# A change to a kernel

A Trainium2 kernel in Tile. Each change is traced through the code before it is run; then its result is given, and at the end why.

## The inputs

The reference program's inputs, by name, type and shape:

~~~text
L0_attn_hidden_states: float32 [4, 512, 1024]
L0_attn_Wq: float32 [1024, 1024]
L0_attn_Wk: float32 [1024, 1024]
L0_attn_Wv: float32 [1024, 1024]
L0_attn_Wo: float32 [1024, 1024]
L0_ffn_weight: float32 [1024, 1024]
L0_ffn_bias: float32 [1024]
L0_ffn_gate_w: float32 [8, 1024]
L0_ffn_in_channel_scale: float32 [8, 1024]
L0_ffn_out_channel_scale: float32 [8, 1024]
~~~

## The kernel

This version passes the check below. Parts that the changes do not touch are left out, as marked.

~~~python
from contextlib import ExitStack
import numpy as np
import concourse.bass as bass
import concourse.tile as tile
from concourse import mybir
from concourse.masks import make_identity
from concourse._compat import with_exitstack
F32 = mybir.dt.float32
F32R = mybir.dt.float32r
AF = mybir.ActivationFunctionType
ALU = mybir.AluOpType
AX = mybir.AxisListType
PE = mybir.EngineType.PE
DVE = mybir.EngineType.DVE
ACT = mybir.EngineType.Activation
PSUM = bass.MemoryType.PSUM
DRAM = bass.MemoryType.DRAM
B, S, E = 4, 512, 1024
H, D = 16, 64
NE = 8
P = 128
NT = B * S
NC = E // P
NPAIR = H // 2
NGRP = NPAIR // 2
TPB = S // P
HALF = 512
TH = S // 2
MASK_VAL = -1000000000.0
EPS = 1e-05
SCALE = 0.125
T_BANKS = [
    [(0, 0, i) for i in range(4)],
    [(1, 0, i) for i in range(4)],
    [(0, 1, 1), (0, 1, 2), (0, 1, 3), (0, 3, 3)],
    [(1, 1, 1), (1, 1, 2), (1, 1, 3), (1, 3, 3)],
    [(0, 2, 2), (0, 2, 3), (1, 2, 2), (1, 2, 3)],
]
def t_place(h, j):
    return [(h, 0), (2 + h, 0), (4, 256 * h), (2 + h, 384)][j]
@with_exitstack
# ... lines 42 to 56 left out
):
    nc = tc.nc
    ctx.enter_context(tc.manual_schedule(engines={PE}))
    cp = ctx.enter_context(tc.tile_pool(name="const", bufs=1))
    st = ctx.enter_context(tc.tile_pool(name="stats", bufs=4))
    sgp = ctx.enter_context(tc.tile_pool(name="sign", bufs=1))
    dp = ctx.enter_context(tc.tile_pool(name="spill", bufs=1, space=DRAM))
    ident = cp.tile([P, P], F32, name="ident")
    make_identity(nc, ident)
    mask = cp.tile([P, P], F32, name="mask")
    nc.gpsimd.memset(mask, 0.0)
    nc.gpsimd.affine_select(
        out=mask,
        in_=mask,
        compare_op=ALU.is_ge,
        fill=MASK_VAL,
# ... lines 73 to 76 left out
    eps = cp.tile([P, 1], F32, name="eps")
    nc.gpsimd.memset(eps, EPS)
    warm = cp.tile([P, 1], F32, name="warm")
    nc.scalar.activation(warm, eps, AF.Sqrt)
    gw = cp.tile([P, NC, 32], F32, name="gw")
    nc.gpsimd.memset(gw, 0.0)
    isc = cp.tile([P, E], F32R, name="isc")
    osc = cp.tile([P, E], F32R, name="osc")
    high = cp.tile([P, 8], F32, name="high")
# ... lines 86 to 96 left out
    row_kind = cp.tile([P, 3], F32, name="row_kind")
    xn_d = dp.tile([B, TPB, P, E], F32, name="xn_d")
    at_d = dp.tile([B, TPB, P, E], F32, name="at_d")
    rt_d = dp.tile([B, TPB, 32, P], F32, name="rt_d")
    sg = {n: sgp.tile([P, E], F32R, name=f"sg{n}") for n in range(NC - 1)}
    actx, pctx = ExitStack(), ExitStack()
    xp = ctx.enter_context(tc.tile_pool(name="xn", bufs=2))
    xip = ctx.enter_context(tc.tile_pool(name="xin", bufs=2))
    rtp = ctx.enter_context(tc.tile_pool(name="rt", bufs=2))
    ring = ctx.enter_context(tc.tile_pool(name="ring", bufs=4, space=PSUM))
    def right(*a, **k):
        return actx.enter_context(tc.tile_pool(*a, side="right", **k))
    def left(*a, **k):
        return pctx.enter_context(tc.tile_pool(*a, **k))
    qk = right(name="qkv", bufs=4)
    pp = right(name="probs", bufs=2)
    ptp = right(name="probsT", bufs=1)
    ps_sc = right(name="ps_sc", bufs=2, space=PSUM)
    fp = left(name="forms", bufs=1)
    wp = left(name="w", bufs=3)
    tmp = left(name="tmp", bufs=2)
    tabs = left(name="tables", bufs=1)
    cos_sb = tabs.tile([P, S], F32, name="cos_sb")
    sin_sb = tabs.tile([P, S], F32, name="sin_sb")
    def bank(name):
        return ring.tile([P, S], F32, tag="r", name=name)
    def tp_bank(name):
        return bank(name).rearrange("p (t q) -> p t q", t=TPB)
    X, xin = {}, {}
    X1 = xp.tile([P, TPB, E], F32, tag="X", name="x_0")
    def load_x(b, t):
        if b == 0:
            xt = X1[:, t, :]
        else:
            xt = xip.tile([P, E], F32, tag="x", name=f"x_{b}_{t}")
        nc.sync.dma_start(out=xt, in_=x[(b * TPB + t) * P : (b * TPB + t + 1) * P, :])
        xin[b, t] = xt
    BN, MV = {}, {}
    def half_statistics(b, t, j):
        if j == 0:
            BN[b, t] = st.tile([P, 2, 6], F32, tag="bn", name=f"bn_{b}_{t}")
        tc.keep_in_program_order(
            nc.vector.bn_stats(BN[b, t][:, j, :], xin[b, t][:, j * HALF : (j + 1) * HALF])
        )
    def deviation(b, t):
        stats = BN[b, t]
        mv = st.tile([P, 2], F32, tag="mv", name=f"mv_{b}_{t}")
        nc.vector.bn_aggr(mv, stats)
        std = st.tile([P, 1], F32, tag="std", name=f"std_{b}_{t}")
        nc.scalar.activation(std, mv[:, 1:2], AF.Sqrt, bias=eps)
        MV[b, t] = mv, std
    def normalize(b, t):
        xt = xin[b, t]
        mv, std = MV[b, t]
        rstd = st.tile([P, 1], F32, tag="rstd", name=f"rstd_{b}_{t}")
        nc.vector.reciprocal(rstd, std)
        nc.vector.tensor_scalar(xt, xt, mv[:, 0:1], rstd, op0=ALU.subtract, op1=ALU.mult)
    def layernorm(b, t):
        half_statistics(b, t, 0)
        half_statistics(b, t, 1)
        deviation(b, t)
        normalize(b, t)
    def transpose_x(b, t, g):
        if b not in X:
            X[b] = xp.tile([P, NC, S], F32, tag="X", name=f"X_{b}")
        tp = tp_bank(f"xtp_{b}_{t}_{g}")
        for j in range(4):
            c = 4 * g + j
            nc.tensor.transpose(tp[:, j, :], xin[b, t][:, c * P : (c + 1) * P], ident)
        dst = X[b][:, 4 * g : 4 * g + 4, t * P : (t + 1) * P]
        if (g == 0 and b > 0) or (g == 1 and (b, t) == (0, TPB - 1)):
            nc.vector.tensor_copy(dst, tp)
        else:
            nc.scalar.copy(dst, tp)
        if g == 1:
            nc.sync.dma_start(
                out=xn_d[b, t].rearrange("p (c q) -> p c q", c=NC),
                in_=X[b][:, :, t * P : (t + 1) * P],
            )
    W, Q, K, V = {}, {}, {}, {}
# ... lines 177 to 182 left out
    def load_half_w(key, i):
        if i == 0:
            W[key] = wp.tile([P, 2, NC, P], F32, tag="w", name="w_%d_%d_%d" % key)
        nc.sync.dma_start(
            out=W[key][:, i].rearrange("p c n -> p (c n)"),
            in_=wqk[key[1], key[2]][:, i * E : (i + 1) * E],
        )
    waiting = [(key, i) for key in keys for i in range(2) if key[2] == 2 or i == 0]
    def load_w():
# ... lines 192 to 195 left out
        if m < 2:
            W[key] = wp.tile([P, 2, NC, P], F32, tag="w", name=f"w_{b}_{g}_{m}")
            nc.sync.dma_start(out=W[key].rearrange("p i c n -> p (i c n)"), in_=wqk[g, m])
        else:
            W[key, i] = wp.tile([P, NC, 2 * P], F32, tag="w", name=f"w_{b}_{g}_{m}_{i}")
# ... lines 201 to 203 left out
    SF, TF = {}, {}
    def quarters_w(key):
        if key[2] < 2:
            w = W[key]
            return w[:, 0, :4, :], w[:, 0, 4:, :], w[:, 1, :4, :], w[:, 1, 4:, :]
        w, v = W[key, 0], W[key, 1]
        return w[:, :4, :], w[:, 4:, :], v[:, :4, :], v[:, 4:, :]
    def quarters_x(b):
        t = X[b]
        return t[:, :4, :TH], t[:, :4, TH:], t[:, 4:, :TH], t[:, 4:, TH:]
    def form_w(key, n):
# ... lines 215 to 220 left out
        else:
            cols = 2 * P if n == 3 else P
            f = fp.tile([P, 4 * cols], F32, tag=f"S{n}", name="S%d_%d_%d_%d" % (n, *key))
# ... lines 224 to 232 left out
    def form_x(b, n):
        b11, b12, b21, b22 = quarters_x(b)
        if n > 1:
            f = fp.tile([P, 4, TH], F32, tag=f"T{n}", name=f"T{n}_{b}")
        elif b < B - 1:
            f = sgp.tile([P, 4, TH], F32, tag="last", name=f"T1_{b}")
# ... lines 239 to 248 left out
    def rotary(u, m, c):
        sc = SCALE if m == 0 else 1.0
        rot = qk.tile([P, S], F32, tag=f"rot{m}", name="rot%d_%d_%d_%d" % (m, *u))
        sw = tmp.tile([P, S], F32, tag="sw", name="sw%d_%d_%d_%d" % (m, *u))
        for r in range(0, P, 64):
            nc.scalar.activation(sw[r : r + 32, :], c[r + 32 : r + 64, :], AF.Copy, scale=sc)
            nc.scalar.activation(sw[r + 32 : r + 64, :], c[r : r + 32, :], AF.Copy, scale=sc)
        nc.vector.scalar_tensor_tensor(rot, c, sc, cos_sb, op0=ALU.mult, op1=ALU.mult)
        nc.gpsimd.tensor_tensor(sw, sw, sin_sb, op=ALU.mult)
        nc.gpsimd.tensor_tensor(rot, rot, sw, op=ALU.add)
        (Q, K)[m][u] = rot
    def project_qk(key):
        b, g, m = key
        pos = keys.index(key)
        after = keys[pos + 1] if pos + 1 < len(keys) else None
        a11, a12, a21, a22 = quarters_w(key)
        b11, b12, b21, b22 = quarters_x(b)
        un = "%d_%d_%d" % key
        c = [tmp.tile([P, S], F32, tag="c", name=f"c_{un}_{i}") for i in range(2)]
        def product(ps, wq, xq):
            for k in range(4):
                nc.tensor.matmul(
                    ps, lhsT=wq[:, k, :], rhs=xq[:, k, :], start=(k == 0), stop=(k == 3)
                )
                yield
        def halves(n):
            ps = bank(f"pj_{un}_{n}")
            return ps, ps[:, :TH], ps[:, TH:]
        def part(n):
            return tmp.tile([P, TH], F32, tag=f"part{n}", name=f"part_{un}_{n}", bufs=1)
        def add(out, ps, x):
            nc.vector.tensor_tensor(out, ps, x, op=ALU.add)
        _, p, r = halves(1)
        yield from product(p, a11, b11)
        yield from product(r, a12, b21)
        p1 = tmp.tile([P, S], F32, tag="part1", name=f"part_{un}_1", bufs=1)[:, :TH]
        nc.scalar.copy(p1, p)
        add(c[0][:, :TH], r, p1)
        if turn:
            rotary(*turn.pop(0))
        _, p, r = halves(2)
# ... lines 290 to 301 left out
        if pos:
            ps, p, r = halves(3)
            yield from product(r, SF[key, 1], TF[b, 1])
        else:
            ps, p, r = bank3
        if after:
# ... lines 308 to 311 left out
        p5 = tmp.tile([P, S], F32, tag="part1", name=f"part_{un}_5", bufs=1)[:, :TH]
        nc.scalar.copy(p5, r)
        nc.gpsimd.tensor_tensor(u2, u2, p5, op=ALU.add)
        nc.vector.tensor_tensor(
            c[1].rearrange("p (h n) -> p h n", h=2),
            ps.rearrange("p (h n) -> p h n", h=2),
            u3[:, None, :].to_broadcast((P, 2, TH)),
            op=ALU.add,
        )
        load_w()
        _, p, _ = halves(4)
        yield from product(p, SF[key, 4], b22)
        add(c[0][:, TH:], p, u2)
        if after and after[2] < 2:
            form_w(after, 4)
# ... lines 327 to 329 left out
    def project_v(key):
        b, g, _ = key
        pos = keys.index(key)
        after = keys[pos + 1] if pos + 1 < len(keys) else None
        a11, a12, a21, a22 = quarters_w(key)
        b11, b12, b21, b22 = quarters_x(b)
        un = "%d_%d_%d" % key
        for n in range(2):
            for i in range(2):
                V[b, g + n, i] = qk.tile(
                    [P, TPB, P], F32, tag="v", name=f"v_{b}_{g + n}_{i}", bufs=6
                )
        def product(n, wq, xq):
            ps = bank(f"pj_{un}_{n}").rearrange("p (t c) -> p t c", t=2)
            for j in range(2):
                for k in range(4):
# ... lines 346 to 354 left out
        PS = {}
        def quarter(n, i, h):
            return V[b, g + n, i][:, 2 * h : 2 * h + 2, :]
        def by_group(ps, n):
            return ps[:, :, n * P : (n + 1) * P]
        def part(n):
            p = tmp.tile([P, S], F32, tag="part1", name=f"part_{un}_{n}", bufs=1)
            p = p.rearrange("p (t c) -> p t c", t=2)
            nc.scalar.copy(p, PS[n])
            return p
        def add(out, ps, x):
            for n in range(2):
                nc.vector.tensor_tensor(
                    quarter(n, *out), by_group(PS[ps], n), x(n), op=ALU.add
                )
# ... lines 370 to 402 left out
        if after:
            form_w(after, 4)
    def projections(b):
        for key in keys:
            if key[0] == b:
                yield from (project_v if key[2] == 2 else project_qk)(key)
    turn = []
    PR, PT = {}, {}
    def probs(u, i):
        if i % 2:
            return PR[u, i]
        return PR[u, 0][:, :, P * i // 2 : P * i // 2 + (i + 1) * P]
    def scores(blocks):
        for u, i, ps in blocks:
            for h in range(2):
                r = h * D
                nc.tensor.matmul(
                    ps[:, h, :],
                    lhsT=Q[u][r : r + D, i * P : (i + 1) * P],
                    rhs=K[u][r : r + D, : (i + 1) * P],
                    start=True,
                    stop=True,
                )
        for u, i, ps in blocks:
            un = "%d_%d_%d" % u
            pt = probs(u, i)
            diag = ps[:, :, i * P : (i + 1) * P]
            nc.vector.tensor_tensor(
                diag, diag, mask[:, None, :].to_broadcast((P, 2, P)), op=ALU.add
            )
            nmx = st.tile([P, 2], F32, tag="nmx", name=f"nmx_{un}_{i}")
            nc.vector.tensor_reduce(nmx, ps, AX.X, ALU.max, negate=True)
            ssum = st.tile([P, 2], F32, tag="ssum", name=f"ssum_{un}_{i}")
            for h in range(2):
                nc.scalar.activation(
                    pt[:, h, :],
                    ps[:, h, :],
                    AF.Exp,
                    bias=nmx[:, h : h + 1],
                    accum_out=ssum[:, h : h + 1],
                )
            rs = st.tile([P, 2], F32, tag="rs", name=f"rs_{un}_{i}")
            nc.vector.reciprocal(rs, ssum)
            for h in range(2):
                nc.gpsimd.tensor_scalar(
                    pt[:, h, :], pt[:, h, :], rs[:, h : h + 1], 1.0,
                    op0=ALU.mult, op1=ALU.mult,
                )
    def sc_bank(u, n):
        return ps_sc.tile([P, 2, S], F32, tag="sc", name="sc_%d_%d_%d_%d" % (*u, n))
    def new_probs(u, n, cols, bufs):
        PR[u, n] = pp.tile(
            [P, 2, cols], F32, tag=f"p{n}", name="p%d_%d_%d_%d" % (n, *u), bufs=bufs
        )
    def scores_1(units):
        ps = sc_bank(units[0], 1)
        for u in units:
            new_probs(u, 1, 2 * P, 3)
        scores([(u, 1, ps[:, :, n * TH : (n + 1) * TH]) for n, u in enumerate(units)])
    def scores_3(units):
        for u in units:
            new_probs(u, 3, S, 2)
        scores([(u, 3, sc_bank(u, 3)) for u in units])
    def scores_02(units):
        blocks = []
        for u in units:
            new_probs(u, 0, S, 2)
            ps = sc_bank(u, 0)
            blocks += [(u, 2, ps[:, :, P:]), (u, 0, ps[:, :, :P])]
        scores(blocks)
    def transpose_p(u, n):
        un = "%d_%d_%d" % u
        if u not in PT:
            PT[u] = ptp.tile([P, 5, S], F32, tag="pT", name=f"pT_{un}")
        tp = tp_bank(f"ptp_{un}_{n}")
        for k, (h, j, i) in enumerate(T_BANKS[n]):
            nc.tensor.transpose(tp[:, k, :], probs(u, i)[:, h, j * P : (j + 1) * P], ident)
        dst = PT[u][:, n, :]
        src = tp.rearrange("p j q -> p (j q)")
        if n % 2:
            nc.vector.tensor_copy(dst, src)
        else:
            nc.scalar.copy(dst, src)
    def values(u):
        b, g, i = u
        pr = g + NGRP * i
        pv = bank("pv_%d_%d_%d" % u)
        for j in range(TPB):
            for h in range(2):
                r = h * D
                n, o = t_place(h, j)
                nc.tensor.matmul(
                    pv[r : r + D, j * P :],
                    lhsT=V[u][:, j, r : r + D],
                    rhs=PT[u][:, n, o : o + (TPB - j) * P],
                    start=(j == 0),
                    stop=(j == TPB - 1),
                )
        at = V[u].rearrange("p t c -> p (t c)")
        nc.vector.tensor_copy(at, pv)
        nc.sync.dma_start(
            out=at_d[b].rearrange("t p (c q) -> p t c q", c=NC)[:, :, pr, :],
            in_=at.rearrange("p (t q) -> p t q", t=TPB),
        )
    R = {}
    def router(b, step):
        if step == 0:
            lg = bank(f"lg_{b}")[:, :P]
            for c in range(NC):
                for t in range(TPB):
                    nc.tensor.matmul(
                        lg[32 * t : 32 * t + 32, :],
                        lhsT=gw[:, c, :],
                        rhs=X[b][:, c, t * P : (t + 1) * P],
                        start=(c == 0),
                        stop=(c == NC - 1),
                    )
            R["lg"] = st.tile([P, P], F32, tag="r", name=f"lgs_{b}", bufs=1)
            nc.scalar.copy(R["lg"], lg)
        elif step == 1:
            lt = bank(f"lt_{b}")[:, :P]
            nc.tensor.transpose(lt, R["lg"], ident)
            ltg = lt.rearrange("p (t e) -> p t e", e=32)[:, :, :NE]
            nmx = st.tile([P, TPB], F32, tag="rmx", name=f"rmx_{b}")
            nc.vector.tensor_reduce(nmx, ltg, AX.X, ALU.max)
            ex = st.tile([P, TPB, 32], F32, tag="r", name=f"rex_{b}", bufs=1)
            exv = ex[:, :, :NE]
            nc.vector.tensor_tensor(
                exv, ltg, nmx[:, :, None].to_broadcast((P, TPB, NE)), op=ALU.subtract
            )
            nc.scalar.activation(exv, exv, AF.Exp)
            ssum = st.tile([P, TPB], F32, tag="rsum", name=f"rsum_{b}")
            nc.vector.tensor_reduce(ssum, exv, AX.X, ALU.add)
            rs = st.tile([P, TPB], F32, tag="rrs", name=f"rrs_{b}")
            nc.vector.reciprocal(rs, ssum)
            nc.vector.tensor_tensor(
                exv, exv, rs[:, :, None].to_broadcast((P, TPB, NE)), op=ALU.mult
            )
            hi = st.tile([P, TPB, NE], F32R, tag="rhi", name=f"rhi_{b}", bufs=1)
            nc.vector.tensor_copy(hi, exv)
            hi = hi.bitcast(F32)
            for n in (3, 2):
                nc.vector.tensor_tensor(
                    ex[:, :, n * NE : (n + 1) * NE], exv, hi, op=ALU.subtract
                )
            for n in (1, 0):
                nc.vector.tensor_copy(ex[:, :, n * NE : (n + 1) * NE], hi)
            R["ex"] = ex
        else:
            rt = bank(f"rt_{b}")[:, :P]
            nc.tensor.transpose(rt, R["ex"].rearrange("p t e -> p (t e)"), ident)
            rT = st.tile([P, P], F32, tag="rT", name=f"rT_{b}", bufs=1)
            nc.vector.tensor_copy(rT, rt)
            for t in range(TPB):
                nc.sync.dma_start(out=rt_d[b, t], in_=rT[32 * t : 32 * t + 32, :])
    staged, scales, scales_done = {}, [], []
    def load_sign(n):
        staged[n] = xip.tile([P, E], F32, tag="x", name=f"wb_{n}")
        nc.sync.dma_start(out=staged[n], in_=wb[n // 4, n % 4])
    def load_scales(src):
        v = xip.tile([P, E], F32, tag="x", name="scales")
        nc.sync.dma_start(out=v, in_=src)
        scales.append(v)
    def split_scales(dst):
        v = scales.pop(0)
        h, low, sign = (row_kind[:, n : n + 1] for n in range(3))
        pin = tc.keep_in_program_order
        if not scales_done:
            pin(nc.vector.tensor_reduce(h, high, AX.X, ALU.max))
            pin(nc.vector.tensor_scalar(low, h, -1.0, 1.0, op0=ALU.mult, op1=ALU.add))
            pin(nc.vector.tensor_scalar(sign, h, 2.0, -1.0, op0=ALU.mult, op1=ALU.add))
        scales_done.append(dst)
        pin(nc.vector.tensor_copy(dst, v))
        pin(nc.vector.tensor_scalar(v, v, low, None, op0=ALU.mult))
        pin(
            nc.vector.scalar_tensor_tensor(
                dst, dst.bitcast(F32), sign, v, op0=ALU.mult, op1=ALU.add
            )
        )
    def make_sign(n):
        if n == NC - 1:
            sg[n] = sgp.tile([P, E], F32R, tag="last", name=f"sg{n}")
        for j in range(2):
            cols = slice(j * HALF, (j + 1) * HALF)
            wj, sj = staged[n][:, cols], sg[n][:, cols]
            tc.keep_in_program_order(nc.vector.tensor_scalar(sj, wj, 0.0, None, op0=ALU.is_lt))
            nc.vector.scalar_tensor_tensor(
                sj, wj, 0.0, sj.bitcast(F32), op0=ALU.is_gt, op1=ALU.subtract
            )
    pairs = [(b, t) for b in range(B) for t in range(TPB // 2)]
    XP, RT, HI, LO, Z = {}, {}, {}, {}, {}
    def load_xn(q):
        b, t = pairs[q]
        if q < 2:
            if q == 0:
                XP["first"] = xp.tile([P, 2, 2, NC, P], F32, tag="X", name="xp_01")
            XP[q] = XP["first"][:, q]
        else:
            XP[q] = xsp.tile([P, 2, NC, P], F32, tag="xp", name=f"xp_{q}")
        for i in range(2):
            nc.sync.dma_start(out=XP[q][:, i].rearrange("p c q -> p (c q)"), in_=xn_d[b, t + 2 * i])
        RT[q] = rtp.tile([P, 2, P], F32R, tag="rt", name=f"rt_{q}")
        for j in range(4):
# ... lines 606 to 609 left out
    def score_banks(name):
        both = [ps_sc.tile([P, 2, S], F32, tag="sc", name=f"{name}_{n}") for n in range(2)]
        return [both[n // 2][:, n % 2, :] for n in range(4)]
    def ring_banks(name):
        return [bank(f"{name}_{n}") for n in range(4)]
    def in_scales(q, banks=ring_banks):
        ps = [v.rearrange("p (r i q) -> p r i q", i=2, r=2) for v in banks(f"is_{q}")]
        for r in range(2):
            for j in range(4):
                rows, c = slice(32 * j, 32 * j + 32), 4 * r + j
                nc.tensor.matmul(
                    ps[j][:, r, :, :],
                    lhsT=isc[rows, c * P : (c + 1) * P],
                    rhs=RT[q][rows, :, :],
                    start=True,
                    stop=True,
                )
        by_j = XP[q].rearrange("p i (r j) q -> p i r j q", j=4)
# ... lines 628 to 630 left out
    def split(q, i):
        HI[q, i] = hl.tile([P, NC, P], F32R, tag="hi", name=f"hi_{q}_{i}")
        LO[q, i] = hl.tile([P, NC, P], F32R, tag="lo", name=f"lo_{q}_{i}")
        for c in range(0, NC, 4):
            xs, hi, lo = (v[:, c : c + 4, :] for v in (XP[q][:, i], HI[q, i], LO[q, i]))
            nc.scalar.copy(hi, xs)
            sub = nc.vector.tensor_tensor(lo, xs, hi.bitcast(F32), op=ALU.subtract)
            if q == 0:
                tc.keep_in_program_order(sub)
    z_place = {}
    def out_scales(q, banks=ring_banks):
        ps = banks(f"os_{q}")
        for n in range(4):
            i, k = n // 2, n % 2
            nc.tensor.matmul(
                ps[n],
                lhsT=RT[q][32 * n : 32 * n + 32, i, :],
                rhs=osc[32 * n : 32 * n + 32, k * HALF : (k + 1) * HALF],
                start=True,
                stop=True,
            )
        for n in range(4):
            i, k = n // 2, n % 2
            Z[q, i] = z_place[q % 2][i]
            nc.scalar.copy(Z[q, i][:, k * HALF : (k + 1) * HALF], ps[n])
    def keep_warm(n):
        idle = bank("idle")[:, :P]
        for _ in range(n):
            nc.tensor.transpose(idle, ident, ident)
# ... lines 660 to 666 left out
    waiting.pop(0)
    nc.sync.dma_start(out=gw[:, :, :NE], in_=gate_wT.rearrange("(c p) e -> p c e", p=P))
    load_w()
    load_w()
    nc.sync.dma_start(out=cos_sb, in_=cos)
    nc.sync.dma_start(out=sin_sb, in_=sin)
    fill = projections(0)
    with tc.manual_schedule(engines={DVE, ACT}):
        half_statistics(0, 0, 0)
        half_statistics(0, 0, 1)
        deviation(0, 0)
        for t in range(TPB):
            if t + 1 < TPB:
                half_statistics(0, t + 1, 0)
            else:
                form_w(keys[0], 3)
            normalize(0, t)
            transpose_x(0, t, 0)
            if t + 1 < TPB:
                half_statistics(0, t + 1, 1)
                deviation(0, t + 1)
# ... lines 688 to 694 left out
        form_w(keys[0], 1)
        form_x(0, 1)
        form_x(0, 2)
        form_w(keys[0], 2)
        form_x(0, 4)
        form_w(keys[0], 4)
    def attention_pieces(k, late):
        units = [(*groups[k], i) for i in range(2)]
        w, v = late
        def pt(u):
            return [lambda n=n: transpose_p(u, n) for n in range(5)] if u else []
        def with_values(scores_of, u):
            def both():
                scores_of(units)
                if u:
                    values(u)
            return both
        def wait():
            pass
        pieces = [
            *pt(w),
            with_values(scores_1, w),
            *pt(v),
            with_values(scores_3, v),
            wait,
            lambda: scores_02(units),
            wait,
            wait,
        ]
        return pieces, units
    def interleave(pieces, fill, n_fill):
        done = 0
        for n, piece in enumerate(pieces):
            piece()
            while done * len(pieces) < (n + 1) * n_fill:
                next(fill)
                done += 1
    late = None, None
    for k, (b, g) in enumerate(groups):
        pieces = []
        if k > 0:
            pieces, late = attention_pieces(k - 1, late)
        extra = []
        if g == 0:
            routing = [lambda n=n: router(b, n) for n in range(3)]
            if k == 0:
                nothing = lambda: None
                pieces = [
                    routing[0],
                    lambda: (load_scales(in_scale), load_scales(out_scale)),
                    routing[1],
                    nothing,
                    routing[2],
                    lambda: split_scales(isc),
                    nothing,
                    nothing,
                    nothing,
                ]
            else:
                if b < B - 1:
                    pieces.insert(7, routing[0])
                pieces.insert(10, routing[1])
                pieces.insert(13, routing[2])
        elif g == 1 and b + 1 < B:
            pieces.insert(12, lambda: [load_x(b + 1, t) for t in range(2)])
            if b == 0:
                pieces.insert(1, lambda: split_scales(osc))
        elif g > 1 and b + 1 < B:
            t0 = 2 * (g - 2)
            for t in range(t0, t0 + 2):
                layernorm(b + 1, t)
            extra = [
                lambda t=t, h=h: transpose_x(b + 1, t, h) for t in range(t0, t0 + 2) for h in range(2)
            ]
            if g == 2:
                extra.append(lambda: [load_x(b + 1, t) for t in (2, 3)])
        step = max(1, (len(pieces) + len(extra)) // (len(extra) + 1))
        for n, e in enumerate(extra):
            pieces.insert(min(len(pieces), (n + 1) * step + n), e)
        if len(pieces) > 18:
            pieces.append(lambda: None)
        if k in (5, 9, 12, 13):
            n = {5: 0, 9: 2, 12: 4, 13: 6}[k]
            pieces.insert(8, lambda: make_sign(n + 1))
            pieces.insert(4, lambda: make_sign(n))
            pieces.insert(0, lambda: (load_sign(n), load_sign(n + 1)))
        if b == B - 1:
            if g < 2:
                load_xn(g)
            if g in (1, 2):
                pieces.insert(3, lambda: in_scales(g - 1, score_banks))
            if g == 3:
                z_place[0] = [xip.tile([P, E], F32, tag="x", name=f"z0_{i}") for i in range(2)]
                pieces.insert(3, lambda: out_scales(0, score_banks))
        if k == 11:
            pieces.append(lambda: router(b + 1, 0))
        interleave(pieces, fill, 3 * 7 * 4 if k else 3 * 7 * 4 - 8)
        if g == NGRP - 1:
            for _ in fill:
                pass
            if b + 1 < B:
                for n in (3, 1, 2, 4):
# ... lines 797 to 799 left out
    def pool(side="left", **k):
        return ctx.enter_context(tc.tile_pool(side=side, reuse_waits="tile", **k))
# ... lines 802 to 805 left out
    bias_sb = vec.tile([P, E], F32, name="bias_sb")
    nc.sync.dma_start(out=bias_sb, in_=bias.to_broadcast((P, E)))
    quarter = {}
    for f, k in ((0, 1), (0, 0), (1, 1), (1, 0)):
        w = wop.tile([P, 4, HALF], F32, name=f"wo{f}{k}")
        for n in range(2):
            nc.sync.dma_start(
                out=w[:, 2 * n : 2 * n + 2, :].rearrange("p c n -> p (c n)"), in_=wo[k, 2 * f + n]
            )
# ... lines 815 to 820 left out
    rest = xp.tile([P, 2, 4, HALF], F32, tag="X", name="z1_t4")
    t4 = rest[:, 1]
    z_place[1] = [rest[:, 0, 2 * i : 2 * i + 2, :].rearrange("p c n -> p (c n)") for i in range(2)]
    def sum_wo(n, c):
        out_, x0, x1 = {
            1: (t1, b12, b11),
            2: (t2, b22, t1),
            3: (t3, b22, b12),
            4: (t4, b21, t2),
        }[n]
        tc.keep_in_program_order(
            nc.vector.tensor_tensor(out_[:, c, :], x0[:, c, :], x1[:, c, :], op=ALU.subtract)
        )
    def ffn(q, i, k):
        cols = slice(k * HALF, (k + 1) * HALF)
        acc = bank(f"ff_{q}_{i}_{k}")
        for c in range(NC):
            for part in (HI, LO):
                nc.tensor.matmul(
# ... lines 840 to 842 left out
                    start=(c == 0 and part is HI),
                    stop=(c == NC - 1 and part is LO),
                )
            if c % 2 and c < NC - 1:
                yield
        gate(q, i, k, acc)
        yield
    def gate(q, i, k, acc):
        cols = slice(k * HALF, (k + 1) * HALF)
        z = Z[q, i][:, cols]
        nc.vector.tensor_tensor(z, acc, z, op=ALU.mult)
        nc.gpsimd.tensor_tensor(z, z, bias_sb[:, cols], op=ALU.add)
        if q > 1:
            silu(q, i, k)
    def silu(q, i, k):
        z = Z[q, i][:, k * HALF : (k + 1) * HALF]
        g = work.tile([P, HALF], F32, tag="g", name=f"g_{q}_{i}_{k}")
        nc.scalar.activation(g, z, AF.Sigmoid)
        nc.gpsimd.tensor_tensor(z, z, g, op=ALU.mult)
    def gated(q):
        for i in range(2):
            for k in range(2):
                yield from ffn(q, i, k)
    def load_at(q):
        b, t = pairs[q]
        place = app if q == 1 else ap0
        AP_[q] = place.tile([P, 2, NC, P], F32, tag="ap", name=f"ap_{q}")
        for i in range(2):
            nc.sync.dma_start(out=AP_[q][:, i].rearrange("p c q -> p (c q)"), in_=at_d[b, t + 2 * i])
    AP_, SA, XR = {}, {}, {}
    load_at(0)
    u0, u1 = units = [(*groups[-1], i) for i in range(2)]
    w, v = late
    sums = iter([(n, c) for n in (1, 3) for c in range(4)])
    def dense(gates, n):
        for _ in range(n):
            next(gates)
            if n > 1:
                nxt = next(sums, None)
                if nxt:
                    sum_wo(*nxt)
    for n in range(5):
        transpose_p(w, n)
    split(0, 0)
    scores_1(units)
    split(0, 1)
    values(w)
    gates = gated(0)
    for ns in ((0, 1), (2, 3), (4,)):
        dense(gates, 2)
        for n in ns:
            transpose_p(v, n)
    scores_3(units)
    values(v)
    dense(gates, 6)
    split(1, 0)
    out_scales(1, score_banks)
    dense(gates, 4)
    for _ in gates:
        pass
    split(1, 1)
    scores_02(units)
    gates = gated(1)
    dense(gates, 10)
    for u in units:
        for ns in ((0, 1), (2, 3), (4,)):
            for n in ns:
                transpose_p(u, n)
            dense(gates, 1)
            if u == u1:
                sum_wo(2, ns[0] // 2)
        values(u)
    sum_wo(2, 3)
    for c in range(4):
        sum_wo(4, c)
    for _ in gates:
        pass
    actx.close()
    app = pool(side="right", name="ap", bufs=1)
    xsp = pool(side="right", name="xs", bufs=1)
    work = pool(side="right", name="work", bufs=2)
# ... lines 924 to 926 left out
    def form_a(q, n):
        a11, a12, a21, a22 = (AP_[q][:, i, 4 * f : 4 * f + 4, :] for i in range(2) for f in range(2))
        s = sp.tile([P, 4, P], F32, tag=f"S{n}", name=f"S{n}_{q}")
# ... lines 930 to 937 left out
        if q > 1:
            tc.keep_in_program_order(form)
    TS = {}
    def sign_sum(n):
        if n == 3:
            TS[n] = [sg[4], sg[5]]
        else:
            t = (app if n == 4 else tsp).tile(
                [P, 2, E], F32R, tag="ap" if n == 4 else f"T{n}", name=f"Tsg{n}"
            )
            TS[n] = [t[:, r, :] for r in range(2)]
# ... lines 949 to 958 left out
    PARTS = {}
    def parts(q, *operands):
        tiles = [
            hl.tile([P, NC, P], F32R, tag=tag, name=f"{tag}_{q}_{operands[0][0]}") for tag in ("hi", "lo")
        ]
        for j, (name, xs) in enumerate(operands):
            if name == "S2":
                s1, a11 = xs
                nc.vector.tensor_tensor(a11, s1, a11, op=ALU.subtract)
                xs = a11
            hi, lo = PARTS[q, name] = [v[:, 4 * j : 4 * j + 4, :] for v in tiles]
            nc.scalar.copy(hi, xs)
            nc.vector.tensor_tensor(lo, xs, hi.bitcast(F32), op=ALU.subtract)
    def quarters(q):
        return (XP[q][:, i, 4 * f : 4 * f + 4, :] for i in range(2) for f in range(2))
    def first_parts(q):
        a11, a12, a21, a22 = quarters(q)
        s3 = work.tile([P, HALF], F32, tag="g", name=f"S3_ff_{q}")
        s3 = s3.rearrange("p (c q) -> p c q", c=4)
        nc.vector.tensor_tensor(s3, a11, a21, op=ALU.subtract)
        nc.vector.tensor_tensor(a21, a21, a22, op=ALU.add)
        parts(q, ("a11", a11), ("S2", (a21, a11)))
        return lambda: parts(q, ("a12", a12), ("S3", s3))
    def gated_by_strassen(q):
        a11, a12, a21, a22 = quarters(q)
        signs11, signs21, signs22 = ([sg[n], sg[n + 1]] for n in (0, 2, 6))
        def product(lhs, rhs, name, ps=None):
            first = ps is None
            if first:
                ps = bank(f"ff_{q}_{name}")
            for c in range(4):
                for part in PARTS[q, lhs]:
# ... lines 991 to 999 left out
        def part(n):
            return sp.tile([P, HALF], F32, tag=f"part{n}", name=f"part_ff_{q}_{n}")
        def summed(i, k, ps, u):
            c = work.tile([P, HALF], F32, tag="c", name=f"cf_{q}_{i}_{k}")
            nc.vector.tensor_tensor(c, ps, u, op=ALU.add)
            gate(q, i, k, c)
        one = product("a11", signs11, 1)
        p1 = part(1)
        nc.scalar.copy(p1, one)
        ps = product("S2", TS[2], 6)
        u2 = part(2)
        nc.vector.tensor_tensor(u2, ps, p1, op=ALU.add)
        parts(q, ("S1", a21), ("a22", a22))
        gate(q, 0, 0, product("a12", signs21, 2, one))
        ps = product("S3", TS[3], 7)
        u3 = part(3)
        nc.vector.tensor_tensor(u3, ps, u2, op=ALU.add)
# ... lines 1017 to 1024 left out
    def project_out(q):
        b, t = pairs[q]
        rows = [slice((b * TPB + t + 2 * i) * P, (b * TPB + t + 2 * i + 1) * P) for i in range(2)]
        last = q == len(pairs) - 1
        xr_order = [(0, 0), (1, 0), (1, 1), (0, 1)] if last else [(0, 0), (1, 1), (1, 0), (0, 1)]
        def load_xr():
            i, k = xr_order.pop(0)
            XR[i, k] = work.tile([P, HALF], F32, tag="xr", name=f"xr_{q}_{i}_{k}")
            nc.sync.dma_start(out=XR[i, k], in_=x[rows[i], k * HALF : (k + 1) * HALF])
        load_xr()
        load_xr()
        a11, a12, a21, a22 = (AP_[q][:, i, 4 * f : 4 * f + 4, :] for i in range(2) for f in range(2))
        def product(n, lhs, rhs, ps=None):
            first = ps is None
            if first:
                ps = ps_wo.tile([P, HALF], F32, tag="wo", name=f"wo_{q}_{n}")
# ... lines 1041 to 1050 left out
        def part(n):
            return sp.tile([P, HALF], F32, tag=f"part{n}", name=f"part_{q}_{n}")
        def finish(i, k, ps, u=None):
            z = Z[q, i][:, k * HALF : (k + 1) * HALF]
            if u is not None:
                c = work.tile([P, HALF], F32, tag="c", name=f"c_{q}_{i}_{k}")
                nc.vector.tensor_tensor(c, ps, u, op=ALU.add)
                ps = c
            nc.vector.tensor_tensor(z, ps, z, op=ALU.mult)
            nc.gpsimd.tensor_tensor(z, z, XR[i, k], op=ALU.add)
            if xr_order:
                load_xr()
        def ahead_of(i, k, u):
            cols = slice(k * HALF, (k + 1) * HALF)
            c = work.tile([P, HALF], F32, tag="g", name=f"uz_{i}_{k}")
            nc.gpsimd.tensor_tensor(c, u, Z[q, i][:, cols], op=ALU.mult)
            nc.gpsimd.tensor_tensor(c, c, XR[i, k], op=ALU.add)
            return c
        def finish_last(i, cols, ps, c, queue):
            z = Z[q, i][:, cols]
            nc.vector.tensor_tensor(z, ps, z, op=ALU.mult)
            nc.vector.tensor_tensor(z, z, c, op=ALU.add)
            queue.dma_start(out=out[rows[i], cols], in_=z)
        yield
        one = product(1, a11, b11)
        p1 = part(1)
        nc.scalar.copy(p1, one)
        ps = product(6, SA[q, 2], t2)
        u2 = part(2)
        nc.vector.tensor_tensor(u2, ps, p1, op=ALU.add)
        yield
        finish(0, 0, product(2, a12, b21, one))
        ps = product(7, SA[q, 3], t3)
        u3 = part(3)
        nc.vector.tensor_tensor(u3, ps, u2, op=ALU.add)
# ... lines 1086 to 1097 left out
        ps = product(4, a22, t4)
# ... lines 1099 to 1107 left out
        for n in range(2):
            ps = ps_wo.tile([P, TH], F32, tag="wo", name=f"wo_{q}_3_{n}")
# ... lines 1110 to 1142 left out
        for _ in project_out(q):
# ... lines 1144 to 1153 left out
def _rotary_tables():
    f = np.float32
    inv = (f(1.0) / (f(10000.0) ** (np.arange(0, D, 2, dtype=f) / f(D)))).astype(f)
    ang = (np.arange(S, dtype=f)[None, :] * inv[:, None]).astype(f)
    return np.tile(np.cos(ang), (4, 1)).astype(f), np.tile(np.sin(ang), (4, 1)).astype(f)
def kernel(**inputs):
# ... lines 1160 to 1163 left out
    def by_group(w):
        w = w.reshape(E, H, D // 2, 2).transpose(0, 1, 3, 2).reshape(E, E)
        w = w.reshape(NC, P, 2, NGRP, P).transpose(3, 1, 2, 0, 4)
        return w.reshape(NGRP, P, 2 * E)
    def by_two_groups(w):
        w = w.reshape(NC, P, 2, NGRP // 2, 2 * P).transpose(3, 2, 1, 0, 4)
        return np.ascontiguousarray(w.reshape(NGRP // 2, 2, P, 2 * E))
    def by_half(w):
        return np.ascontiguousarray(
            w.reshape(4, 2, P, 2, HALF).transpose(3, 0, 2, 1, 4).reshape(2, 4, P, E)
        )
    cos, sin = _rotary_tables()
    arrays = {
# ... lines 1177 to 1183 left out
        "in_scale": np.tile(a["in_channel_scale"], (P // NE, 1)),
        "out_scale": np.tile(a["out_channel_scale"], (P // NE, 1)),
# ... lines 1186 to 1189 left out
    args = [
        nc.dram_tensor(f"in_{n}", v.shape, mybir.dt.from_np(v.dtype), kind="ExternalInput").ap()
        for n, v in arrays.items()
    ]
    args.append(nc.dram_tensor("out_0", (NT, E), F32, kind="ExternalOutput").ap())
# ... lines 1195 to 1199 left out
~~~

## The check

Each version is built for the chip and then run in the instruction-level simulator with its race detector on. The run must end, and the outputs must be finite and agree with the reference within bounds. A version can fail by a data race, a semaphore race, a deadlock, NaN or inf, wrong values, a read of memory that it has not written, or a refusal by the build. The simulator fills memory that was never written with NaN and refuses most reads of bytes that still belong to an earlier tile. Tile gives a tile its slot at its first write; tiles of one tag take their slots in the order in which the code first writes them, while other ready work may be reordered; a deadlock over slots is found when the kernel is built. The race detector takes semaphore waits and drains, with what follows from them, as order. Queue order serves between TensorE's matmuls and transposes, except in the row-tile case below; on another engine it does not order a compute instruction's write after an earlier compute instruction's read, whatever the distance. It also counts as data races, when nothing orders them, two engines on one PSUM bank and 32-partition quadrant, reads included; two matmuls from different row tiles of one tiling mode into one bank and quadrant; and two Pool instructions in which different Q7 cores both read or both write the same 16 partitions, the cores being counted from each operand's start partition. A wait on an engine's compute instruction covers its earlier compute instructions. Most reads of SBUF or PSUM bytes last written under another tensor's name are refused, padding included.

## Change 1, to the kernel above

~~~diff
--- before.py
+++ after.py
@@ -29,6 +29,8 @@
 MASK_VAL = -1000000000.0
 EPS = 1e-05
 SCALE = 0.125
+QCOL = [0, P, 3 * P, 6 * P]
+OFF = [0, 128, 256, 224]
 T_BANKS = [
     [(0, 0, i) for i in range(4)],
     [(1, 0, i) for i in range(4)],
@@ -409,23 +411,30 @@
     turn = []
     PR, PT = {}, {}
     def probs(u, i):
-        if i % 2:
-            return PR[u, i]
-        return PR[u, 0][:, :, P * i // 2 : P * i // 2 + (i + 1) * P]
-    def scores(blocks):
-        for u, i, ps in blocks:
+        return PR[u][:, :, QCOL[i] : QCOL[i] + (i + 1) * P]
+    SC = {}
+    def scores(u):
+        un = "%d_%d_%d" % u
+        PR[u] = pp.tile([P, 2, 10 * P], F32, tag="p", name=f"p_{un}")
+        SC[u, 1] = bank(f"sc_{un}_1").rearrange("p (h n) -> p h n", h=2)
+        SC[u, 3], both = (
+            ps_sc.tile([P, 2, S], F32, tag="sc", name=f"sc_{un}_{n}") for n in (3, 0)
+        )
+        SC[u, 2], SC[u, 0] = both[:, :, P:], both[:, :, :P]
+        for i in (1, 3, 2, 0):
             for h in range(2):
                 r = h * D
                 nc.tensor.matmul(
-                    ps[:, h, :],
+                    SC[u, i][:, h, :],
                     lhsT=Q[u][r : r + D, i * P : (i + 1) * P],
                     rhs=K[u][r : r + D, : (i + 1) * P],
                     start=True,
                     stop=True,
                 )
-        for u, i, ps in blocks:
-            un = "%d_%d_%d" % u
-            pt = probs(u, i)
+    def softmax(u, *tiles):
+        un = "%d_%d_%d" % u
+        for i in tiles:
+            pt, ps = probs(u, i), SC[u, i]
             diag = ps[:, :, i * P : (i + 1) * P]
             nc.vector.tensor_tensor(
                 diag, diag, mask[:, None, :].to_broadcast((P, 2, P)), op=ALU.add
@@ -448,32 +457,33 @@
                     pt[:, h, :], pt[:, h, :], rs[:, h : h + 1], 1.0,
                     op0=ALU.mult, op1=ALU.mult,
                 )
-    def sc_bank(u, n):
-        return ps_sc.tile([P, 2, S], F32, tag="sc", name="sc_%d_%d_%d_%d" % (*u, n))
-    def new_probs(u, n, cols, bufs):
-        PR[u, n] = pp.tile(
-            [P, 2, cols], F32, tag=f"p{n}", name="p%d_%d_%d_%d" % (n, *u), bufs=bufs
-        )
-    def scores_1(units):
-        ps = sc_bank(units[0], 1)
-        for u in units:
-            new_probs(u, 1, 2 * P, 3)
-        scores([(u, 1, ps[:, :, n * TH : (n + 1) * TH]) for n, u in enumerate(units)])
-    def scores_3(units):
-        for u in units:
-            new_probs(u, 3, S, 2)
-        scores([(u, 3, sc_bank(u, 3)) for u in units])
-    def scores_02(units):
-        blocks = []
-        for u in units:
-            new_probs(u, 0, S, 2)
-            ps = sc_bank(u, 0)
-            blocks += [(u, 2, ps[:, :, P:]), (u, 0, ps[:, :, :P])]
-        scores(blocks)
+    def by_quarter(t):
+        return t.rearrange("p (a n) -> p a n", a=4)
+    def transpose_blocks(u):
+        y = ptp.tile([P, 20 * P], F32, tag="pT", name="y_%d_%d_%d" % u)
+        out = by_quarter(y).rearrange("p b (h n) -> p h b n", h=2)
+        for j in range(TPB):
+            for i in range(j, TPB):
+                src = probs(u, i)[:, :, j * P : (j + 1) * P]
+                o = OFF[j] + 32 * (i - j)
+                tc.keep_in_program_order(
+                    nc.vector.transpose(
+                        out[:, :, :, o : o + 32], src.rearrange("p h (b c) -> p h b c", b=4)
+                    )
+                )
+        PT[u] = by_quarter(PR[u].rearrange("p h n -> p (h n)"))
+        for n in range(4):
+            for a in range(4):
+                b = (a + n) % 4
+                nc.sync.dma_start(
+                    out=PT[u][32 * b : 32 * b + 32, a, :],
+                    in_=by_quarter(y)[32 * a : 32 * a + 32, b, :],
+                )
     def transpose_p(u, n):
         un = "%d_%d_%d" % u
         if u not in PT:
-            PT[u] = ptp.tile([P, 5, S], F32, tag="pT", name=f"pT_{un}")
+            PT[u] = ptp.tile([P, 20 * P], F32, tag="pT", name=f"pT_{un}")
+            PT[u] = PT[u].rearrange("p (n q) -> p n q", q=S)
         tp = tp_bank(f"ptp_{un}_{n}")
         for k, (h, j, i) in enumerate(T_BANKS[n]):
             nc.tensor.transpose(tp[:, k, :], probs(u, i)[:, h, j * P : (j + 1) * P], ident)
@@ -483,26 +493,34 @@
             nc.vector.tensor_copy(dst, src)
         else:
             nc.scalar.copy(dst, src)
-    def values(u):
+    def values(u, blocks=True):
         b, g, i = u
         pr = g + NGRP * i
         pv = bank("pv_%d_%d_%d" % u)
+        by_block = by_quarter(pv)
         for j in range(TPB):
             for h in range(2):
                 r = h * D
-                n, o = t_place(h, j)
+                if blocks:
+                    o = 320 * h + OFF[j]
+                    dst = by_block[r : r + D, :, 32 * j :]
+                    rhs = PT[u][:, :, o : o + 32 * (TPB - j)]
+                else:
+                    n, o = t_place(h, j)
+                    dst, rhs = pv[r : r + D, j * P :], PT[u][:, n, o : o + (TPB - j) * P]
                 nc.tensor.matmul(
-                    pv[r : r + D, j * P :],
-                    lhsT=V[u][:, j, r : r + D],
-                    rhs=PT[u][:, n, o : o + (TPB - j) * P],
-                    start=(j == 0),
-                    stop=(j == TPB - 1),
-                )
-        at = V[u].rearrange("p t c -> p (t c)")
-        nc.vector.tensor_copy(at, pv)
+                    dst, lhsT=V[u][:, j, r : r + D], rhs=rhs, start=(j == 0), stop=(j == TPB - 1)
+                )
+        at = V[u]
+        if blocks:
+            nc.scalar.copy(
+                at.rearrange("p t (a q) -> p t a q", q=32),
+                pv.rearrange("p (a t q) -> p t a q", a=4, q=32),
+            )
+        else:
+            nc.vector.tensor_copy(at.rearrange("p t c -> p (t c)"), pv)
         nc.sync.dma_start(
-            out=at_d[b].rearrange("t p (c q) -> p t c q", c=NC)[:, :, pr, :],
-            in_=at.rearrange("p (t q) -> p t q", t=TPB),
+            out=at_d[b].rearrange("t p (c q) -> p t c q", c=NC)[:, :, pr, :], in_=at
         )
     R = {}
     def router(b, step):
@@ -701,26 +719,24 @@
     def attention_pieces(k, late):
         units = [(*groups[k], i) for i in range(2)]
         w, v = late
-        def pt(u):
-            return [lambda n=n: transpose_p(u, n) for n in range(5)] if u else []
-        def with_values(scores_of, u):
+        u0, u1 = units
+        def nothing():
+            pass
+        def values_and_scores(before, u):
             def both():
-                scores_of(units)
-                if u:
-                    values(u)
+                if before:
+                    values(before)
+                scores(u)
+                softmax(u, 1, 3)
             return both
-        def wait():
-            pass
-        pieces = [
-            *pt(w),
-            with_values(scores_1, w),
-            *pt(v),
-            with_values(scores_3, v),
-            wait,
-            lambda: scores_02(units),
-            wait,
-            wait,
-        ]
+        pieces = [nothing] * 16
+        if v:
+            pieces[2] = lambda: transpose_blocks(v)
+        pieces[5] = values_and_scores(w, u0)
+        pieces[7] = lambda: softmax(u0, 2, 0)
+        pieces[10] = lambda: transpose_blocks(u0)
+        pieces[11] = values_and_scores(v, u1)
+        pieces[13] = lambda: softmax(u1, 2, 0)
         return pieces, units
     def interleave(pieces, fill, n_fill):
         done = 0
@@ -752,9 +768,8 @@
                 ]
             else:
                 if b < B - 1:
-                    pieces.insert(7, routing[0])
-                pieces.insert(10, routing[1])
-                pieces.insert(13, routing[2])
+                    pieces[1] = routing[0]
+                pieces[3], pieces[8] = routing[1:]
         elif g == 1 and b + 1 < B:
             pieces.insert(12, lambda: [load_x(b + 1, t) for t in range(2)])
             if b == 0:
@@ -771,8 +786,6 @@
         step = max(1, (len(pieces) + len(extra)) // (len(extra) + 1))
         for n, e in enumerate(extra):
             pieces.insert(min(len(pieces), (n + 1) * step + n), e)
-        if len(pieces) > 18:
-            pieces.append(lambda: None)
         if k in (5, 9, 12, 13):
             n = {5: 0, 9: 2, 12: 4, 13: 6}[k]
             pieces.insert(8, lambda: make_sign(n + 1))
@@ -881,37 +894,38 @@
                 nxt = next(sums, None)
                 if nxt:
                     sum_wo(*nxt)
-    for n in range(5):
-        transpose_p(w, n)
     split(0, 0)
-    scores_1(units)
+    transpose_blocks(v)
+    values(w)
+    scores(u0)
+    softmax(u0, 1, 3)
     split(0, 1)
-    values(w)
     gates = gated(0)
-    for ns in ((0, 1), (2, 3), (4,)):
-        dense(gates, 2)
-        for n in ns:
-            transpose_p(v, n)
-    scores_3(units)
-    values(v)
+    dense(gates, 2)
+    softmax(u0, 2, 0)
     dense(gates, 6)
     split(1, 0)
     out_scales(1, score_banks)
-    dense(gates, 4)
+    dense(gates, 6)
+    values(v)
+    scores(u1)
+    softmax(u1, 1, 3)
+    transpose_blocks(u0)
     for _ in gates:
         pass
     split(1, 1)
-    scores_02(units)
     gates = gated(1)
+    dense(gates, 2)
+    softmax(u1, 2, 0)
     dense(gates, 10)
-    for u in units:
-        for ns in ((0, 1), (2, 3), (4,)):
-            for n in ns:
-                transpose_p(u, n)
-            dense(gates, 1)
-            if u == u1:
-                sum_wo(2, ns[0] // 2)
-        values(u)
+    for ns in ((0, 1), (2, 3), (4,)):
+        for n in ns:
+            transpose_p(u1, n)
+        dense(gates, 1)
+        sum_wo(2, ns[0] // 2)
+    values(u0)
+    dense(gates, 1)
+    values(u1, blocks=False)
     sum_wo(2, 3)
     for c in range(4):
         sum_wo(4, c)
~~~

### Trace

1. Hunks in order.
- Constants `QCOL`, `OFF`: column offsets for the probabilities and for the transposed blocks.
- `probs`, `scores(u)`, `softmax`: one tile `PR[u]`, tag "p", [P, 2, 1280], bufs 2. `SC[u, 1]` now comes from `bank(...)` (ring, tag "r"), viewed as [P, 2, 256]. `SC[u, 3]` and `both` come from `ps_sc`, tag "sc". Softmax is split off.
- `sc_bank`, `new_probs`, `scores_1/3/02` removed. `transpose_blocks` added: tile `y`, tag "pT", [P, 2560], VectorE transposes, 16 SBUF-to-SBUF DMAs into `PR[u]`.
- `transpose_p`: `PT[u]` shaped [P, 2560], viewed as [P, 5, 512].
- `values`: a block layout for `dst` and `rhs`, and a ScalarE copy from `pv` into `V[u]`.
- `attention_pieces`: 16 pieces in a new order.
- Router pieces placed at indices 1, 3, 8; the padding piece removed.
- Tail: new order of scores, softmax, transposes and values.

2. When does the new code first run? At k = 0 the pieces are router and scale work only. At k = 1, `attention_pieces(0, (None, None))` gives `pieces[5] = values_and_scores(None, u0)`. So `scores(u0)` with u0 = (0, 0, 0) is the first new work, ahead of any `transpose_blocks`.

3. Do the views in `scores` have the right shapes? `probs(u, i)` covers columns 0:128, 128:384, 384:768 and 768:1280 for i = 0 to 3, disjoint and inside 1280. The output widths are 256 for i = 1, 512 for i = 3, 384 for i = 2 (`both[:, :, P:]`) and 128 for i = 0 (`both[:, :, :P]`). Each equals the width `(i + 1) * P` of `rhs`, so shapes agree.

4. Which banks do the score matmuls write? A `ps_sc` tile is [P, 2, 512] fp32, 4096 bytes per partition: h = 0 in one bank, h = 1 in the next. `bank` returns [P, 512] fp32, 2048 bytes, one bank. After `rearrange("p (h n) -> p h n", h=2)`, h = 0 is bytes 0 to 1023 and h = 1 is bytes 1024 to 2047 of that same bank.

5. Which row tiles do they use? `lhsT=Q[u][r : r + D, ...]` and `rhs=K[u][r : r + D, ...]` have r = 0 for h = 0 and r = 64 for h = 1, K = 64 each. The Trainium skill, page "TensorE: Matmul & The Clock Gate", states that the row tile follows the operands' start partition and that matmuls in distinct row groups run concurrently. The two heads are therefore two row tiles of one tiling mode. Each output spans 128 partitions, all four quadrants.

6. Run the loop `for i in (1, 3, 2, 0)`:
- i = 1, h = 0: rows 0–63, ring bank, columns 0:256.
- i = 1, h = 1: rows 64–127, same ring bank, columns 256:512.
- i = 3: h = 0 into bank A0, h = 1 into bank A1.
- i = 2 and i = 0: h = 0 into B0 twice from rows 0–63, h = 1 into B1 twice from rows 64–127.
For i = 3, 2, 0 every bank sees a single row tile. The removed `scores_1` also kept h in separate banks, sharing a bank only between units of the same h. The pair for i = 1 is new: two row tiles, one bank, the same quadrants, issued back to back.

7. Does anything order that pair? The two matmuls write disjoint columns and share no data dependence. No other instruction lies between them, and the second needs no wait that follows from the first: its operands `Q[u]` and `K[u]` are the tiles the first one already reads. Tile gives two TensorE instructions queue order only, which does not serve across row tiles. The Trainium skill, page "PSUM — Partial Sum Buffer", states that different row tiles must not access one bank at the same time and that disjoint addresses in the same bank and quadrant still collide. The check counts this pair as a data race, first at u = (0, 0, 0) and again for every unit.

8. Could the build refuse for space? Old probabilities per partition: p1 2048 × 3, p3 4096 × 2, p0 4096 × 2, total 22528 bytes. New: 10240 × 2 = 20480. Tag "pT" stays at 10240. PSUM holds ring 4 banks plus `ps_sc` 2 × 2, unchanged at 8. Space shrinks.

9. Could slots deadlock? Tag "p", two slots: in group k, `values(w)` precedes `scores(u0)` in piece 5 and `values(v)` precedes `scores(u1)` in piece 11, each freeing the slot needed next. Tag "sc": `scores(u0)` takes both slots, freed by `softmax(u0, 1, 3)` and by piece 7, before piece 11. Tag "pT": `y` is freed by its own 16 DMAs. In the tail `out_scales(1, score_banks)` follows `softmax(u0, 2, 0)` and precedes `scores(u1)`. For b = 3 the inserts at position 3 land before the score pieces. The ring use inside `project_qk` and `project_v` is partly left out. The printed lines show no cycle.

10. Is `y` fully written before the DMAs read it? Each (b, h) run has 320 columns. j = 0 writes 0:128, j = 1 writes 128:224, j = 2 writes 256:320, j = 3 writes 224:256. All 320 are covered once, on 128 partitions, under the name `y`.

11. Are the block values right? The Trainium skill, page "VectorE: DVE Perf Modes", states that this transpose works on independent 32×32 blocks. So `y` at partition 32a + c, quarter b, column o + q holds the probability of query 32a + q and key 32b + c. The DMA moves it to partition 32b + c, quarter a. In `values`, `rhs` is [128, 4, 32(4 − j)] and `dst` starts at column 32j of each quarter, so column (a, t, q) is query tile t. The copy `"p (a t q) -> p t a q"` restores the order. Heads use output partitions 0–63 and 64–127, different quadrants, with full K = 128. The DMAs overwrite `PR[u]`, the same tile the transposes read, and Tile orders that. Whether the builder accepts a 4-D transpose or the 3-D matmul output is not visible in the printed lines.

12. Tail counts. `gated` yields 16 times. The first use consumes 2 + 6 + 6 = 14; the second 2 + 10 + 3 + 1 = 16, which just fits. `sums` has 8 items, all consumed in `dense(gates, 2)` and `dense(gates, 6)`. `transpose_blocks(u0)` precedes `transpose_p(u1, ...)` on tag "pT", so the single slot passes on.

13. Weighing. Space, slots, coverage of `y` and the block arithmetic close. A refusal of the new transpose operands remains a lesser possibility not shown by any printed line. The collision of steps 6 and 7 occurs on every schedule, in the first `scores` call. The forecast is a data race on the ring bank holding `SC[u, 1]`, between the h = 0 and h = 1 matmuls from different row tiles.

Verdict before the run: it fails with a data race (chance of passing: 4 in 100).

### Result

The version failed with a data race.

~~~text
PsumBankConflict: PSUM bank conflict (core 0): PE WRITE(sc_0_0_0_1_667) and the earlier PE WRITE(sc_0_0_0_1_667) both use PSUM bank 2, partitions 0-31, and nothing orders them: the earlier instruction is PE instruction #235 and engine PE is only synchronized with PE instructions through #214. PSUM collision: two Tensor Engine matmuls from different row tiles (stationary operands at SBUF partitions 0 and 64, tiling mode 64x128) write the same PSUM bank quadrant (partitions 0-127 and 0-127) without ordering. The PE array runs different row tiles of one tiling mode concurrently; on trn2 this is NRT error 1004 (PSUM_COLLISION) at 4 or more fp32 columns per matmul and silently wrong sums at 1-2 columns.
Prior Instruction I-670 :  PE Matmult wait:S[DVE_49]>=83 out=[dt.float32@sc_0_0_0_1_667_set:[[512, 128], [1, 256]]] in=[dt.float32@rot1_0_0_0_536_set:[[512, 64], [1, 256]], dt.float32@rot0_0_0_0_435_set+128:[[512, 64], [1, 128]]] start_tensor_calc=True stop_tensor_calc=True tile_size=(64, 128) tile_position=(0, 0) 
Current Instruction I-671 :  PE Matmult out=[dt.float32@sc_0_0_0_1_667_set+256:[[512, 128], [1, 256]]] in=[dt.float32@rot1_0_0_0_536_set+32768:[[512, 64], [1, 256]], dt.float32@rot0_0_0_0_435_set+32896:[[512, 64], [1, 128]]] start_tensor_calc=True stop_tensor_calc=True tile_size=(64, 128) tile_position=(64, 0)  update:S[PE_49]+=2
~~~

## Trying a fix

Steps 6 and 7 found this: I-670 and I-671 are the h = 0 and h = 1 matmuls of `SC[u, 1]`, at tile positions (0, 0) and (64, 0), both in bank 2 and unordered. A two-bank `ps_sc` tile separates the heads; tiles 2 and 0 must then be scored later.

~~~diff
--- before.py
+++ after.py
@@ -414,13 +414,16 @@
         return PR[u][:, :, QCOL[i] : QCOL[i] + (i + 1) * P]
     SC = {}
-    def scores(u):
+    def scores(u, *tiles):
         un = "%d_%d_%d" % u
-        PR[u] = pp.tile([P, 2, 10 * P], F32, tag="p", name=f"p_{un}")
-        SC[u, 1] = bank(f"sc_{un}_1").rearrange("p (h n) -> p h n", h=2)
-        SC[u, 3], both = (
-            ps_sc.tile([P, 2, S], F32, tag="sc", name=f"sc_{un}_{n}") for n in (3, 0)
-        )
-        SC[u, 2], SC[u, 0] = both[:, :, P:], both[:, :, :P]
-        for i in (1, 3, 2, 0):
+        if tiles[0] == 1:
+            PR[u] = pp.tile([P, 2, 10 * P], F32, tag="p", name=f"p_{un}")
+            low, SC[u, 3] = (
+                ps_sc.tile([P, 2, S], F32, tag="sc", name=f"sc_{un}_{n}") for n in (1, 3)
+            )
+            SC[u, 1] = low[:, :, :TH]
+        else:
+            both = ps_sc.tile([P, 2, S], F32, tag="sc", name=f"sc_{un}_0")
+            SC[u, 2], SC[u, 0] = both[:, :, P:], both[:, :, :P]
+        for i in tiles:
             for h in range(2):
                 r = h * D
@@ -433,4 +436,5 @@
                 )
     def softmax(u, *tiles):
+        scores(u, *tiles)
         un = "%d_%d_%d" % u
         for i in tiles:
@@ -727,5 +731,4 @@
                 if before:
                     values(before)
-                scores(u)
                 softmax(u, 1, 3)
             return both
@@ -898,5 +901,4 @@
     transpose_blocks(v)
     values(w)
-    scores(u0)
     softmax(u0, 1, 3)
     split(0, 1)
@@ -909,5 +911,4 @@
     dense(gates, 6)
     values(v)
-    scores(u1)
     softmax(u1, 1, 3)
     transpose_blocks(u0)
~~~

Each head now keeps its own bank for every score tile. Tag "sc" still has two slots: tiles 1 and 3 take both, and the tile for 2 and 0 is written only after the code of `softmax(u, 1, 3)`, so no wait points forward. The ring loses a user. `Q` and `K` of u1 live until piece 13, as for the old `scores_02`. The main risk is a hidden fault in the block transposes, their DMAs or the values. Chance of passing: 72 in 100.

The patched version passed the check.

The patched version passed, so the separate banks and the later scores for tiles 2 and 0 hold in the simulator; it was not run on a chip. The patch cures the fault. It gives up the ring bank for `SC[u, 1]` and the issue of all four score tiles at once: the scores for 2 and 0 now wait for an "sc" slot that `softmax(u, 1, 3)` frees.

## Why change 1 failed

The deciding rule comes from the Trainium skill, page "PSUM — Partial Sum Buffer": two TensorE writes from different row tiles of one tiling mode must not meet in one bank and quadrant, even at disjoint columns, and queue order does not keep them apart. A chip would be harmed too (not run). Before the change, `sc_bank` protected the same matmul lines: its [P, 2, S] shape gave each head its own bank.

The trace in hindsight. Steps 4 to 7 decided it, and they hold.

Step 9 rested partly on left-out lines of `project_qk` and `project_v`; the failing version built, so it had no slot cycle. The doubt in steps 11 and 13 about the 4-D transpose and the 3-D matmul output is settled: the build accepted both. The patched version keeps `transpose_blocks` and `values` unchanged, and the tail's order apart from the scores of tiles 2 and 0, which bears out steps 10 to 12 in the simulator only. The patched version's pass showed no second fault.

To carry over. When a change repacks matmul outputs into fewer PSUM banks, list for each bank and 32-partition quadrant the operand start partitions of the matmuls that write it; matmuls from different row tiles of one tiling mode with no wait or explicit drain between them must not share a bank and quadrant, even at disjoint columns.
